# A change to a kernel

A Trainium2 kernel in raw Bass. Each change is traced through the code before it is run; then its result is given, and at the end why.

## The inputs

From the reference program:

~~~python
kernel_name = 'mk_prb_d2_jaxref_r8_0c3c84'
~~~

The reference program's inputs, by name, type and shape:

~~~text
L0_attn_x: float32 [8, 512, 128]
L0_attn_Q: float32 [64, 128, 16]
L0_attn_K: float32 [64, 128, 16]
L0_attn_V: float32 [64, 128, 16]
L0_attn_W: float32 [128, 64, 16]
L0_ffn_router_weight: float32 [32, 128]
L0_ffn_e_score_bias: float32 [32]
L0_ffn_gate_up_proj: float32 [32, 128, 128]
L0_ffn_down_proj: float32 [32, 128, 64]
L0_ffn_shared_gate_w: float32 [128, 128]
L0_ffn_shared_up_w: float32 [128, 128]
L0_ffn_shared_down_w: float32 [128, 128]
L1_attn_norm_w: float32 [128]
L1_attn_Wq: float32 [128, 128]
L1_attn_Wk: float32 [128, 64]
L1_attn_Wv: float32 [128, 64]
L1_attn_Wo: float32 [128, 128]
L1_attn_gate: float32 []
L1_attn_log_temperature: float32 []
L1_ffn_qweights: int32 [6, 128, 128]
L1_ffn_scales: float32 [6, 128, 8]
L1_ffn_biases: float32 [6, 128]
L1_ffn_lora_a: float32 [6, 32, 128]
L1_ffn_lora_b: float32 [6, 128, 32]
L1_ffn_ln_gamma: float32 [3, 128]
L1_ffn_ln_beta: float32 [3, 128]
~~~

## The kernel

This version passes the check below. Parts that the changes do not touch are left out, as marked.

~~~python
from contextlib import ExitStack
import concourse.bass as bass
from concourse import mybir
F32 = mybir.dt.float32
F32R = mybir.dt.float32r
BF16 = mybir.dt.bfloat16
I32 = mybir.dt.int32
U32 = mybir.dt.uint32
ACT = mybir.ActivationFunctionType
ALU = mybir.AluOpType
AX = mybir.AxisListType.X
P = 128
B, T, D = 8, 512, 128
# ... lines 14 to 16 left out
E, I, TOPK = 32, 64, 6
# ... lines 18 to 32 left out
G = 4
# ... lines 34 to 41 left out
TURNS = 5
VHALVES = H0 * DQ // 512
FILLS = TILES * VHALVES
RROWS = 3
# ... lines 46 to 62 left out
def build(nc, a, out_dram):
    with ExitStack() as ctx:
# ... lines 65 to 68 left out
        x_all = sb("x_all", [P, B, TILES, D])
# ... lines 70 to 122 left out
        rrow = sb("rrow", [P, RROWS, T])
# ... lines 124 to 140 left out
        acc_cols = rrow[:, 2, :]
        spread = crow[:, 0, :].rearrange("p (t d) -> p t d", d=D)
# ... lines 143 to 162 left out
        flat_rrow = rrow[:, :, :].rearrange("p n t -> p (n t)")
# ... lines 164 to 176 left out
        kn1 = [rows(room[g][:, 6 * T:7 * T]) for g in range(G)]
        y1t = [room[g][:, 7 * T:8 * T] for g in range(G)]
        QK = (H1 + KV1) * HD1
        sq1 = [rows(room[g][:, 6 * T:6 * T + TILES * QK]) for g in range(G)]
        psum = ctx.enter_context(nc.psum_tensor("psum", [P, 8, 512], F32))
        bank = [psum[:, i, :] for i in range(8)]
        TURN_BANK0 = [7, 2, 3, 5, 4]
        TURN_BANK0_FIRST = [6, 2, 3, 5, 4]
        def turn_bank(n, s):
            return bank[(TURN_BANK0 if n % PAIRS else TURN_BANK0_FIRST)[s]]
        def turn_bank1(k, s):
            if k == 2 * B - 1:
# ... lines 189 to 196 stand in the diff
        WEIGHTS_BANK = bank[6]
        UNIT_BANKS = [bank[0:2], bank[2:4]]
        def qk_banks(n):
            if n < ROUNDS0 and n % PAIRS < 3:
                return [(bank[4], bank[5]), (bank[6], bank[5]), (bank[7], bank[6])][n % PAIRS]
            if n >= ROUNDS0 and (n - ROUNDS0) % G == 1:
                return bank[4], bank[5]
            return bank[6], bank[7]
        VALUE_BANKS = [6, 4, 5]
        VALUE_BANK_FIRST = [2, 3, 4, 5, 4, 7, 4, 7]
        def value_bank(b, f):
            return bank[VALUE_BANKS[f % 3]] if b else bank[VALUE_BANK_FIRST[f]]
# ... lines 209 to 218 left out
        def copied1(n):
            return ROUNDS0 + n - n // G
# ... lines 221 to 276 left out
        pt1_ready = [sem(f"pt1_ready{s}") for s in range(TURNS)]
        spread_ready = sem("spread_ready")
        sums_turned = sem("sums_turned")
        rrow_ready = sem("rrow_ready")
# ... lines 281 to 284 left out
        y_divided = sem("y_divided")
# ... lines 286 to 291 left out
        y_ready = sem("y_ready")
# ... lines 293 to 303 left out
        acc_turned = sem("acc_turned")
        acc_done = sem("acc_done")
        x1_ready = sem("x1_ready")
        rows_done = sem("rows_done")
        rows_ready = sem("rows_ready")
        x1_var_ready = sem("x1_var_ready")
# ... lines 310 to 345 left out
        GROUPS = B // G
# ... lines 347 to 376 left out
        def _(sp):
            def load_x(b):
                sp.dma_start(x_all[:, b, :, :], x_v[b, :, :, :]).then_inc(x_loaded[b], 16)
            wqkv_v = a["wqkv"].rearrange("p (a b n) -> p a b n", a=3, n=P)
            half = TILES // 2
            sp.dma_start(x_all[:, 0, 0:half, :], x_v[0, :, 0:half, :]).then_inc(x_half_loaded, 16)
            sp.dma_start(x_all[:, 0, half:TILES, :], x_v[0, :, half:TILES, :]).then_inc(x_loaded[0], 16)
# ... lines 384 to 407 left out
            def spread_sums0(b, p):
                n = b * PAIRS + p
                if n >= RROWS:
                    sp.wait_ge(y_divided, n - RROWS + 1)
                for h in range(2):
                    sp.dma_start(rrow[h * DQ:(h + 1) * DQ, n % RROWS, :], sums[b, p, h, :].partition_broadcast(DQ)).then_inc(rrow0_loaded[n % RROWS], 16)
            for b in range(B):
# ... lines 415 to 428 left out
                if b == B - 2:
                    sp.wait_ge(hm_ready, (B - 1) * (UNITS - 1))
                    sp.wait_ge(y_divided, (B - 1) * PAIRS)
# ... lines 432 to 434 left out
            for b in range(B - 1):
                sp.wait_ge(rows_ready, b + 1)
                sp.dma_start(out_v[b, :, :, :], x_all[:, b, :, :]).then_inc(stored, 16)
            for half in range(2):
                t = slice(*LAST_TILES[half])
                sp.wait_ge(rows_ready, B + half)
                sp.dma_start(out_v[B - 1, :, t, :], x_all[:, B - 1, t, :]).then_inc(stored, 16)
            sp.wait_ge(stored, 16 * (B + 1))
        @block.gpsimd
        def _(pool):
# ... lines 445 to 469 left out
            def spread_sums1(n):
                pool.wait_ge(rinv_ready, ROUNDS0 + 2 * n + 2)
                if n:
                    pool.wait_ge(sums_turned, n)
                heads = rinv1[:, :].rearrange("p (h t) -> p t h", h=H1)
                pool.tensor_copy(spread[:, :, :].rearrange("p t (h m) -> p t h m", h=H1),
                                 heads.unsqueeze(3).to_broadcast([P, TILES, H1, HD1])).then_inc(spread_ready, 1)
            def divide_pair(b, p):
                n = b * PAIRS + p
                pool.wait_ge(rrow0_loaded[n % RROWS], 32 * (n // RROWS + 1))
                pool.wait_ge(y_ready, n + 1)
                pool.tensor_tensor(yt[:, p, :], yt[:, p, :], rrow[:, n % RROWS, :], ALU.mult).then_inc(y_divided, 1)
# ... lines 482 to 499 left out
            def split_w_out0():
                pool.wait_ge(w_out0_hi_ready, 1)
                setup.step(pool.tensor_scalar(w_out0[:, :, :], w_out0[:, :, :], OUT0, None, ALU.mult))
# ... lines 503 to 522 left out
            def second_layer_weights():
# ... lines 524 to 526 left out
                setup.step(pool.tensor_scalar(wf, wf, 1.0 / 7.5, -1.0, ALU.mult, ALU.add))
                pool.wait_ge(v_done, B * FILLS)
                pool.tensor_tensor(lin, wf, qs, ALU.mult).then_inc(wf_ready, 1)
            def inv_sqrt1(b):
                s = slice(b * TILES, (b + 1) * TILES)
                pool.wait_ge(x1_var_ready, b + 1)
                setup.step(pool.tensor_tensor(rstd[:, s], var[:, s], mhalf[:, s], ALU.pow))
                pool.tensor_tensor(nmr[:, s], nmean[:, s], rstd[:, s], ALU.mult)
                setup.step(pool.tensor_tensor(rsmall[:, 1, s], rstd[:, s], rstd[:, s], ALU.mult))
                setup.step(pool.tensor_tensor(rsmall[:, 1, s], rsmall[:, 1, s], mv[:, s, 1], ALU.mult))
                setup.step(pool.tensor_scalar(rsmall[:, 1, s], rsmall[:, 1, s], EPS_RMS, None, ALU.add))
                pool.tensor_tensor(rsmall[:, 0, s], rsmall[:, 1, s], mhalf[:, s], ALU.pow).then_inc(x1_rstd_ready, 1)
# ... lines 539 to 551 left out
            for b in range(B):
# ... lines 553 to 557 left out
                if 0 < b < B - 1:
                    inv_sqrt1(b - 1)
# ... lines 560 to 563 left out
            for q in range(GROUPS):
                n0 = q * G
                def inv_sqrt(k, g):
# ... lines 567 to 569 left out
                    pool.tensor_tensor(nmr[:, s], nmean[:, s], rstd[:, s], ALU.mult).then_inc(nmr_ready, 1)
                def add_rows1(g):
                    pool.wait_ge(tr1_done[g], q + 1)
                    pool.tensor_tensor(xn1[g], xn1[g], x_all[:, n0 + g, :, :], ALU.add).then_inc(xr_ready[g], 1)
# ... lines 574 to 577 left out
                def norm_qk(g):
                    pool.wait_ge(rn1_ready, 2 * (n0 + g) + 2)
                    rn = rn1[:, g, :].rearrange("p (t h) -> p t h", t=TILES)
                    setup.step(pool.tensor_tensor(rn[:, :, 0:H1], rn[:, :, 0:H1], temp1[:, 1:2].unsqueeze(1).to_broadcast([P, TILES, H1]), ALU.mult))
                    qv = qkv1[g][:, :, 0:H1 * HD1].rearrange("p t (h d) -> p t h d", d=HD1)
                    kv = qkv1[g][:, :, H1 * HD1:QK].rearrange("p t (h d) -> p t h d", d=HD1)
                    pool.tensor_tensor(qv, qv, rn[:, :, 0:H1].unsqueeze(3).to_broadcast([P, TILES, H1, HD1]), ALU.mult)
                    kn_v = kn1[g].rearrange("p t (h r d) -> p t h r d", r=H1 // KV1, d=HD1)
                    for r in range(H1 // KV1):
                        last = pool.tensor_tensor(kn_v[:, :, :, r, :], kv,
                                                  rn[:, :, H1:H1 + KV1].unsqueeze(3).to_broadcast([P, TILES, KV1, HD1]), ALU.mult)
                    last.then_inc(qkn_ready, 1)
                def norm_rows1(g):
                    s = slice((n0 + G + g) * TILES, (n0 + G + g + 1) * TILES)
                    x = xn1[g]
                    pool.wait_ge(rows_ready, n0 + g + 1)
                    pool.wait_ge(x1_rstd_ready, n0 + G + g + 1)
                    setup.step(pool.tensor_tensor(x, x_all[:, n0 + G + g, :, :], mv[:, s, 0].unsqueeze(2).to_broadcast([P, TILES, D]), ALU.subtract))
                    pool.tensor_tensor(x, x, rstd[:, s].unsqueeze(2).to_broadcast([P, TILES, D]), ALU.mult).then_inc(row1_ready[g], 1)
# ... lines 597 to 617 left out
                norm_qk(0)
                inv_sqrt(1, 2)
                inv_sqrt(1, 3)
                inv_norms(1, 0)
                add_rows1(3)
                inv_sqrt(2, 0)
                inv_sqrt(2, 1)
                inv_sqrt(2, 2)
                inv_sqrt(2, 3)
                inv_norms(1, 1)
                norm_qk(1)
                for g in range(2, G):
# ... lines 630 to 643 stand in the diff
        def _(act):
            def load_table(func):
                act.activation(table_out[:, :], mhalf[:, 0:1], func)
            act.wait_ge(pool_setup, 1)
            load_table(ACT.Exp)
            def high_wqkv(i):
                ab, pairs = WQKV_PIECES[i]
                act.wait_ge(wqkv_loaded[i], 16)
                act.activation(wqkv_hi[:, ab, pairs, :], wqkv_raw[:, ab, pairs, :], ACT.Copy).then_inc(wqkv_hi_ready, 1)
            high_wqkv(0)
            for half in range(2):
                c = slice(half * T // 2, (half + 1) * T // 2)
                act.wait_ge(tr_done, half + 1)
                act.activation(xt_hi[:, 0, c], bank[4 + half][:, 0:T // 2], ACT.Copy).then_inc(xt_hi_ready, 1)
            act.wait_ge(router_loaded, 16)
            act.activation(rw_hi, rw_raw, ACT.Copy).then_inc(rw_hi_ready, 1)
            high_wqkv(1)
            high_wqkv(2)
            def split_gu(k):
                u = GU_PIECES[k]
                act.wait_ge(gu_loaded, 16)
                act.activation(gu_hi[:, u, :], gu_raw[:, u, :], ACT.Copy).then_inc(gu_hi_ready, 1)
            def second_layer_weights():
                act.wait_ge(w_loaded, W_LOADS)
                act.activation(wqkv1[:, :], wqkv1[:, :], ACT.Copy, scale=norm_w[:, 0:1])
                act.activation(wo1[:, :], wo1[:, :], ACT.Copy, scale=gate1[:, 0:1]).then_inc(act_setup, 1)
# ... lines 670 to 672 left out
            def copy_xt(b):
                act.wait_ge(tr_done, b + 2)
                act.activation(xt_hi[:, b % 2, :], bank[4], ACT.Copy).then_inc(xt_hi_ready, 1)
# ... lines 676 to 691 left out
            def take_values(b, fills):
                for f in fills:
                    t, half = f // VHALVES, f % VHALVES
                    act.wait_ge(v_done, b * FILLS + f + 1)
                    act.activation(v_all[:, t, half * 512:(half + 1) * 512], value_bank(b, f), ACT.Copy).then_inc(v_taken, 1)
            def round_q(n, scale):
                act.wait_ge(qk_done, n * 2 + 1)
                act.activation(qk_hi[:, n % 2, 0, :], qk_banks(n)[0], ACT.Copy, scale=scale).then_inc(qk_hi_ready, 1)
            def round_k(n):
                act.wait_ge(qk_done, n * 2 + 2)
                act.activation(qk_hi[:, n % 2, 1, :], qk_banks(n)[1], ACT.Copy).then_inc(qk_hi_ready, 1)
            def take_tile1(rnd):
                act.wait_ge(turned, turn_count(rnd, 4))
                act.activation(pt[:, :, 0:2, 1, :], turn_bank(rnd, 4).rearrange("p (h j q) -> p h j q", h=2, q=P), ACT.Copy).then_inc(pt4_ready, 1)
# ... lines 706 to 710 left out
                    act.wait_ge(rinv_ready, ROUNDS0 + k - 1)
                for t in CHUNKS[c]:
                    w, o, s = P * (t + 1), SCORE_COL[t], slice(h * TILES + t, h * TILES + t + 1)
                    last = act.activation(probs[:, h * HALF + PROB[t]:h * HALF + PROB[t] + w], bank[score_bank1(k, c) + h][:, o:o + w],
                                          ACT.Exp, bias=mneg[:, s], accum_out=rsum[:, k % 2, s])
                last.then_inc(exp1_done[c][h], 1)
            def take_tile1_1(k):
                act.wait_ge(turned1[4], k + 1)
                act.activation(turned_rows1(k)[:, :, 0:2, 1, :], turn_bank1(k, 4).rearrange("p (h j q) -> p h j q", h=2, q=P), ACT.Copy).then_inc(pt1_ready[4], 1)
            def take_turned1(k, s):
                act.wait_ge(turned1[s], k + 1)
                act.activation(turned_rows1(k)[:, s % 2, :, 3 - s // 2, :], turn_bank1(k, s).rearrange("p (j q) -> p j q", q=P), ACT.Copy).then_inc(pt1_ready[s], 1)
# ... lines 723 to 729 stand in the diff
            def copy_y(n):
                act.wait_ge(y_done, n + 1)
                act.activation(yt[:, n % PAIRS, :], bank[6], ACT.Copy).then_inc(y_ready, 1)
            def high_rows(b, p):
                act.wait_ge(y_divided, b * PAIRS + p + 1)
                act.activation(yt_hi[p], yt[:, p, :], ACT.Copy).then_inc(yt_hi_ready, 1)
            def high_part(n, u):
                if u:
                    act.wait_ge(hm_ready, n // UNITS * (UNITS - 1) + u)
                else:
                    act.wait_ge(su_done, n + 1)
                if u >= 3:
                    act.wait_ge(down_done, n - 2)
                act.activation(hm_hi[u % 3], sg[u % 3], ACT.Copy).then_inc(hi_ready, 1)
            def copy_acc(b):
                act.wait_ge(acc_done, b + 1)
                act.activation(acc_cols, ACC, ACT.Copy).then_inc(acc_copied, 1)
# ... lines 747 to 751 left out
            def copy_combt(b):
                act.wait_ge(combt_done, b + 1)
                act.activation(combt, WEIGHTS_BANK[:, 0:P], ACT.Copy).then_inc(combt_ready, 1)
            def first_layer(b):
# ... lines 756 to 763 left out
                for p in range(PAIRS):
# ... lines 765 to 772 left out
                    elif b:
# ... lines 774 to 785 left out
                    if b == 0 and p >= PAIRS - len(DOWN_PIECES):
                        u = DOWN_PIECES[p - PAIRS + len(DOWN_PIECES)]
                        act.wait_ge(w_loaded, W_LOADS)
                        act.activation(down_hi[:, u, :], down_raw[:, u, :], ACT.Copy).then_inc(down_hi_ready, 1)
                    if b == 0 and p < len(GU_PIECES):
                        split_gu(p)
                    if b == 0 and p == len(GU_PIECES):
                        act.wait_ge(w_loaded, W_LOADS)
                        act.activation(w_out0_hi[:, :, :], w_out0[:, :, :], ACT.Copy, scale=OUT0).then_inc(w_out0_hi_ready, 1)
# ... lines 795 to 820 left out
            def take_ht(q, g, first=0):
                act.wait_ge(tr1_done[g], q + 1)
                act.activation(ht[g], bank[first + g], ACT.Copy).then_inc(ht_ready[g], 1)
            def norm_rows1(n0, g):
                act.wait_ge(x1_rstd_ready, n0 + g + 1)
                for t in range(TILES):
                    k = (n0 + g) * TILES + t
                    last = act.activation(xn1[g][:, t, :], x_all[:, n0 + g, t, :], ACT.Identity, scale=rstd[:, k:k + 1], bias=nmr[:, k:k + 1])
# ... lines 829 to 841 left out
            for q in range(GROUPS):
                n0 = q * G
                def take_qkv1(g):
# ... lines 845 to 847 left out
                    for t in range(TILES):
                        k = (n0 + g) * TILES + t
                        last = act.activation(qkv1[g][:, t, :], o[:, t * QKV1:(t + 1) * QKV1], ACT.Copy, scale=rsmall[:, 0, k:k + 1])
# ... lines 851 to 902 left out
                def copy_y1(g):
                    act.wait_ge(y_done, ROUNDS0 + n0 + g + 1)
                    act.activation(y1t[g], bank[6], ACT.Copy).then_inc(y_ready, 1)
                exps1(2 * n0, 0, 0)
                exps1(2 * n0, 0, 1)
                round_q(ROUNDS0 + n0 + 1, 1.0)
                round_k(ROUNDS0 + n0 + 1)
                exps1(2 * n0, 1, 1)
                exps1(2 * n0, 1, 0)
                for g in range(G):
                    ka = 2 * (n0 + g)
# ... lines 914 to 921 stand in the diff
                        exps1(ka, 1, 1)
                        exps1(ka, 1, 0)
                        exps1(ka, 2, 0)
                        exps1(ka, 2, 1)
                    exps1(kb, 0, 1)
                    exps1(kb, 0, 0)
                    if g == 0:
                        take_turned1(ka, 1)
                        take_turned1(ka, 2)
                        exps1(ka, 2, 0)
# ... lines 932 to 944 stand in the diff
                        exps1(kb + 1, 0, 0)
                        exps1(kb + 1, 0, 1)
                    if g + 2 < G:
                        round_q(ROUNDS0 + n0 + g + 2, 1.0)
                if q + 1 < GROUPS:
                    load_table(ACT.Gelu)
                    take_ht(q + 1, 0)
                take_tile1_1(2 * (n0 + G) - 1)
                if q + 1 == GROUPS:
                    first, second = (slice(lo * P, hi * P) for lo, hi in LAST_TILES)
                    act.wait_ge(y_done, ROUNDS0 + B)
                    act.activation(y1t[G - 1][:, first], LAST_Y_BANKS[0][:, first], ACT.Copy).then_inc(y_ready, 1)
                    act.wait_ge(sums_turned, B)
                    act.wait_ge(y_divided, ROUNDS0 + B - 1)
                    act.activation(rrow[:, 0, second], LAST_SUMS_BANKS[1][:, second], ACT.Copy).then_inc(rrow_ready, 1)
                    break
                take_sums1(n0 + G - 1)
                if q + 1 < GROUPS:
                    take_ht(q + 1, 1)
        @block.vector
        def _(dve):
            chain = Chain(dve, dve_chain, 0)
            def stats0(b):
                dve.wait_ge(x_loaded[b], 16)
                for t in range(TILES):
                    last = dve.bn_stats(stats[:, b * TILES + t, :], x_all[:, b, t, :])
# ... lines 971 to 977 left out
            def norm_tile(b, t, dst):
                return dve.tensor_scalar(dst[:, t, :], x_all[:, b, t, :], mv_b[:, b, t, 0:1], rstd_b[:, b, t:t + 1], ALU.subtract, ALU.mult)
# ... lines 980 to 1010 left out
            def route_probabilities(b):
# ... lines 1012 to 1016 left out
                chain.step(dve.tensor_tensor(rl[:, :, :], rexp[:, :, :], over_experts(ri), ALU.mult))
# ... lines 1018 to 1028 left out
            def route_weights(b):
# ... lines 1030 to 1032 left out
                chain.step(dve.tensor_tensor(comb[:, :, :], comb[:, :, :], rl[:, :, :], ALU.mult))
                chain.step(dve.tensor_reduce(sm, comb[:, :, :], AX, ALU.add))
                chain.step(dve.tensor_scalar(sm, sm, NORM_MIN, None, ALU.max))
            def route_divide():
                chain.step(dve.reciprocal(ri, sm))
                dve.tensor_tensor(comb_et, comb[:, :, :], over_experts(ri), ALU.mult).then_inc(comb_ready, 1)
            def route(b, p):
                if p == 1:
                    route_probabilities(b)
                if p == 2:
                    route_top()
                if p == 3:
                    route_mark()
                if p == 4:
                    route_weights(b)
                if p == 5:
                    route_divide()
                if p == 6 and b < B - 1:
# ... lines 1051 to 1058 stand in the diff
                                         ALU.mult, ALU.subtract).then_inc(qk_lo_ready, 1)
            def rest_k(n):
                dve.wait_ge(qk_hi_ready, n * 2 + 2)
                dve.tensor_tensor(qk_lo[:, n % 2, 1, :], qk_banks(n)[1], qk_hi[:, n % 2, 1, :].bitcast(F32), ALU.subtract).then_inc(qk_lo_ready, 1)
            def take_turned(rnd, steps):
                for s in steps:
                    dve.wait_ge(turned, turn_count(rnd, s))
                    dve.tensor_copy(pt[:, s % 2, :, 3 - s // 2, :], turn_bank(rnd, s).rearrange("p (j q) -> p j q", q=P)).then_inc(pt_ready, 1)
            mneg_h = mneg[:, :].rearrange("p (h t) -> p h t", h=2)
            def row_maxima(rnd, c):
                dve.wait_ge(scored, max_count(rnd, c))
                for t in CHUNKS[c]:
# ... lines 1071 to 1077 left out
            def take_turned1(k, steps):
                for s in steps:
                    dve.wait_ge(turned1[s], k + 1)
                    dve.tensor_copy(turned_rows1(k)[:, s % 2, :, 3 - s // 2, :], turn_bank1(k, s).rearrange("p (j q) -> p j q", q=P)).then_inc(pt1_ready[s], 1)
# ... lines 1082 to 1094 left out
            def first_variances(half):
                s = slice(half * TILES // 2, (half + 1) * TILES // 2)
                dve.wait_ge(x_loaded[0] if half else x_half_loaded, 16)
                for t in range(TILES)[s]:
                    last = dve.bn_stats(stats[:, t, :], x_all[:, 0, t, :])
# ... lines 1100 to 1127 left out
            def gate(n, u):
                dve.wait_ge(silu_done, n + 1)
                dve.tensor_tensor(sg[u % 3], sg[u % 3], UNIT_BANKS[u % 2][1], ALU.mult).then_inc(su_done, 1)
# ... lines 1131 to 1133 left out
            def hidden(b, u):
# ... lines 1135 to 1137 left out
                dve.tensor_tensor(sg[u % 3], sg[u % 3], crow[:, m % CROWS, :], ALU.mult).then_inc(hm_ready, 1)
            def add_rows(b):
                dve.wait_ge(acc_turned, b + 1)
                x = x_all[:, b, :, :].rearrange("p t d -> p (t d)")
                dve.tensor_tensor(x, x, rows_bank(b), ALU.add).then_inc(x1_ready, 1)
# ... lines 1143 to 1148 left out
            def first_layer(b):
# ... lines 1150 to 1159 left out
                        row_maxima(n + 1, 0)
                    route(b, p)
                    take_turned(n, range(3))
                    invert_sums(n)
                    if p < PAIRS - 2:
                        rest_q(n + 2, SCALE0)
                        rest_k(n + 2)
                    if p < PAIRS - 1:
                        take_turned(n, [3])
                    if p == PAIRS - 2 and b:
                        add_rows(b - 1)
                n = b * PAIRS + PAIRS - 1
# ... lines 1172 to 1178 stand in the diff
                        rest_q((b + 1) * PAIRS, SCALE0)
                        rest_k((b + 1) * PAIRS)
                    if u:
                        hidden(b, u)
                    if u and u - 1 not in POOL_LO:
                        low_part(b * UNITS + u - 1, u - 1)
                    if b < B - 1:
                        if u == NORM_AFTER:
                            norm_rows(b + 1, xn)
                    if b < B - 1:
                        if u == ROWS_AFTER:
                            split_xt(b + 1)
                        if u == LOGITS_AFTER:
                            take_logits(b + 1)
                    elif u == LORA_AFTER:
                        add_lora()
                low_part(b * UNITS + UNITS - 1, UNITS - 1)
            def add_row_stats(b, src):
                for t in range(TILES):
                    last = dve.bn_stats(stats[:, b * TILES + t, :], src[:, t, :])
                chain.step(last)
            def row_stats(b, src, out_sem):
                add_row_stats(b, src)
                sum_row_stats(b, out_sem)
            def sum_row_stats(b, out_sem):
                s = slice(b * TILES, (b + 1) * TILES)
                for t in range(TILES):
                    last = dve.bn_aggr(mv[:, b * TILES + t, :], stats[:, b * TILES + t, :])
                chain.step(last)
                dve.tensor_scalar(nmean[:, s], mv[:, s, 0], -1.0, None, ALU.mult)
                dve.tensor_scalar(var[:, s], mv[:, s, 1], EPS, None, ALU.add).then_inc(out_sem, 1)
            def norm_rows1(n0, g):
                dve.wait_ge(x1_rstd_ready, n0 + g + 1)
                for t in range(TILES):
                    k = (n0 + g) * TILES + t
                    last = dve.tensor_scalar(xn1[g][:, t, :], x_all[:, n0 + g, t, :], mv[:, k, 0:1], rstd[:, k:k + 1], ALU.subtract, ALU.mult)
# ... lines 1215 to 1217 left out
            def stats1(q, k, g):
                dve.wait_ge(lin_done, (q * BLOCKS + k) * G + g + 1)
                row_stats(q * G + g, rows(bank[g]), var1_ready)
# ... lines 1221 to 1223 left out
            for q in range(GROUPS):
                n0 = q * G
                def square_qk(g):
                    dve.wait_ge(qkv1_ready, n0 + g + 1)
                    chain.step(dve.tensor_tensor(sq1[g], qkv1[g][:, :, 0:QK], qkv1[g][:, :, 0:QK], ALU.mult))
# ... lines 1229 to 1264 left out
                add_hidden(1, 2)
                rest_k(ROUNDS0 + n0)
                add_hidden(1, 3)
                stats1(q, 2, 2)
                stats1(q, 2, 3)
                row_maxima1(2 * n0, 0)
                take_ffn(0)
                square_qk(3)
                take_ffn(1)
                sum_squares(3)
                take_ffn(2)
                row_maxima1(2 * n0, 1)
# ... lines 1277 to 1282 stand in the diff
                                      ALU.add).then_inc(rows_ready, 1)
                for g in range(G):
# ... lines 1285 to 1292 stand in the diff
                    if g:
                        row_maxima1(ka, 2)
# ... lines 1295 to 1304 stand in the diff
                    if g == 0:
                        for h in range(2):
                            dve.wait_ge(exp1_done[2][h], ka + 1)
# ... lines 1308 to 1314 stand in the diff
                        take_turned1(kb, [3])
                        add_attention(g - 1)
# ... lines 1317 to 1331 stand in the diff
                    y = y1t[G - 1]
                    dve.wait_ge(sums_turned, B)
# ... lines 1334 to 1340 stand in the diff
                        dve.tensor_tensor(x[:, c], LAST_ROWS_BANKS[half][:, c], past[:, c], ALU.add).then_inc(rows_ready, 1)
                    break
# ... lines 1343 to 1349 stand in the diff
                add_attention(G - 1)
                if q + 1 < GROUPS:
                    dve.wait_ge(rows_ready, n0 + G)
                    norm_rows1(n0 + G, G - 1)
                    stats1(q + 1, 0, 2)
        @block.tensor
        def _(pe):
            mm = nc.tensor.matmul
            K = dict(skip_group_check=True)
            def transpose_rows(dst, src):
                for t in range(TILES):
                    last = nc.tensor.transpose(dst[:, t * P:(t + 1) * P], src[:, t, :], ident[:, :])
                return last
# ... lines 1363 to 1367 left out
            def add_lora():
                pe.wait_ge(lora_loaded, 16 * len(lora_loads))
                pe.wait_ge(rinv0_copied, B)
                pe.wait_ge(y_ready, ROUNDS0)
# ... lines 1372 to 1381 left out
            def project_values(b, fills):
                for f in fills:
# ... lines 1384 to 1391 left out
                    elif f >= 3:
                        pe.wait_ge(v_taken, b * FILLS + f - 2)
                    elif f:
# ... lines 1395 to 1442 left out
            def turn1(k, s):
                blocks(turn_bank1(k, s), s).then_inc(turned1[s], 1)
            def turn_blocks(rnd, s):
                blocks(turn_bank(rnd, s), s).then_inc(turned, 1)
            def blocks(dst, s):
                part = [(s % 2, 3, j) for j in range(4)] if s < 2 else [(s % 2, 2, j) for j in range(3)] + [(s % 2, 0, 0)]
                if s == 4:
                    part = [(h, 1, j) for h in range(2) for j in range(2)]
                for i, (h, t, j) in enumerate(part):
                    v = h * HALF + PROB[t] + j * P
                    last = nc.tensor.transpose(dst[:, i * P:(i + 1) * P], probs[:, v:v + P], ident[:, :])
# ... lines 1454 to 1460 stand in the diff
                nc.tensor.transpose(SUMS[0:PAIRS * 2 * TILES, 0:P], rinv0[:, :], ident[:, :]).then_inc(rinv0_turned, 1)
            def weigh_values(Y, heads, m):
                for k in range(TILES):
                    first = max(k, 1)
                    for i, (rows_t, v) in enumerate(heads):
                        c = i * m
                        last = mm(Y[c:c + m, first * P:T], v(k), rows_t[:, k, first:TILES, :].rearrange("p t q -> p (t q)"),
                                  start=(k == 0), stop=(k == TILES - 1), tile_position=(0, c), **K)
                for i, (rows_t, v) in enumerate(heads):
                    c = i * m
                    last = mm(Y[c:c + m, 0:P], v(0), rows_t[:, 3, 2, :], start=False, stop=True, tile_position=(0, c), **K)
# ... lines 1472 to 1500 left out
            def project_last_out(i):
                pe.wait_ge(w_out0_whole, 1)
                pe.wait_ge(y_divided, (B - 1) * PAIRS + 2 * i + 2)
# ... lines 1504 to 1568 left out
            def slot(n):
# ... lines 1570 to 1578 left out
                elif b:
                    project_out(b - 1, 2)
                    project_out(b - 1, 3).then_inc(acc_done, 1)
                if p == PAIRS - 1:
                    if b:
                        pe.wait_ge(x1_ready, b)
# ... lines 1585 to 1588 left out
                if p < PAIRS - 2:
                    if p:
                        pe.wait_ge(y_ready, n)
# ... lines 1592 to 1596 left out
                else:
                    pe.wait_ge(y_ready, n)
# ... lines 1599 to 1620 left out
            def units(b):
# ... lines 1622 to 1630 left out
                pe.wait_ge(y_ready, n)
                weigh_pair(n)
                turn_sums0(b)
                for u in range(2, UNITS):
                    project_unit(b, u)
                    if b < B - 1:
# ... lines 1637 to 1640 left out
                        if u == QK_AFTER:
                            pe.wait_ge(y_ready, n + 1)
# ... lines 1643 to 1646 left out
                    elif u == LORA_AFTER:
                        add_lora()
                    elif u in TURN1_AFTER:
# ... lines 1650 to 1705 left out
            for q in range(GROUPS):
# ... lines 1707 to 1712 left out
                def weigh_batch(g):
                    v1 = (H1 + KV1) * HD1
                    for s in range(TURNS):
                        pe.wait_ge(pt1_ready[s], 2 * (n0 + g) + 2)
# ... lines 1717 to 1727 left out
                def project_qkv(g):
# ... lines 1729 to 1731 left out
                    elif q == 0:
                        pe.wait_ge(acc_copied, B)
                    else:
                        pe.wait_ge(y_divided, ROUNDS0 + n0)
                        pe.wait_ge(rows_ready, n0 - 1)
                    o = psum[:, 6:8, :].rearrange("p b n -> p (b n)")
                    for t in range(TILES):
                        last = mm(o[:, t * QKV1:(t + 1) * QKV1], ht[g][:, t * P:(t + 1) * P], wqkv1[:, :], start=True, stop=True)
                    last.then_inc(qkv1_done, 1)
                def turn_norm(k, g):
                    if g > 1:
                        pe.wait_ge(gt_ready, (q * BLOCKS + k) * G + g - 1)
# ... lines 1744 to 1750 stand in the diff
                    last.then_inc(znt_done, 1)
                def lin_out(k, g):
                    pe.wait_ge(gt_ready, (q * BLOCKS + k) * G + g + 1)
                    mm(bank[g], lin[:, 2 * k + 1, :], gt[g], start=True, stop=True).then_inc(f_done, 1)
                def last_out(g, half):
                    pe.wait_ge(gt_ready, (q * BLOCKS + BLOCKS - 1) * G + g + 1)
                    if half == 0:
                        mm(ffn_bank(g), bias_on[0:96, :], bias_bf[0:96, NLIN - 1, :].unsqueeze(1).to_broadcast([96, TILES, D]), start=True, stop=False, **K)
                    for t in range(half * TILES // 2, (half + 1) * TILES // 2):
                        c = slice(t * P, (t + 1) * P)
                        mm(ffn_bank(g)[:, c], ht[g][:, c], ident[:, :], is_transpose=True, start=False, stop=False, **K)
                        last = mm(ffn_bank(g)[:, c], gt[g][:, c], lin[:, NLIN - 1, :], start=False, stop=True, **K)
# ... lines 1763 to 1795 left out
                pe.wait_ge(qkv1_ready, n0 + G)
                turn_q(0)
                if q == 0:
                    turn_acc(B - 1)
                lin_in(q, 2, 0)
                lin_out(1, 1)
                turn_norm(1, 2)
                if q == 0:
                    pe.wait_ge(x1_ready, B)
                turn_k(0)
                lin_in(q, 2, 1)
                turn_norm(1, 3)
# ... lines 1808 to 1814 stand in the diff
                        last = mm(rows1_bank(g)[:, c], y1t[g][:, c], wo1[:, :], start=True, stop=True)
                    last.then_inc(rows_done, 1)
                def last_rows(half):
                    pe.wait_ge(y_divided, ROUNDS0 + B + half)
                    lo, hi = LAST_TILES[half]
                    for t in range(lo, hi):
                        c = slice(t * P, (t + 1) * P)
                        last = mm(LAST_ROWS_BANKS[half][:, c], y1t[G - 1][:, c], wo1[:, :], start=True, stop=True)
# ... lines 1823 to 1829 stand in the diff
                    pe.wait_ge(pt1_ready[0], k + 1)
                    pe.wait_ge(pt1_ready[1], k + 1)
                    weigh_tile(0, 3, range(0, 2))
                    pe.wait_ge(exp1_done[1][1], k + 1)
                    turn1(k, 3)
                    for h in range(2):
                        pe.wait_ge(exp1_done[2][h], k + 1)
                    turn1(k, 4)
                    weigh_tile(0, 3, range(2, 4))
                    pe.wait_ge(pt1_ready[2], k + 1)
                    pe.wait_ge(pt1_ready[3], k + 1)
# ... lines 1841 to 1843 left out
                    for half, (lo, hi) in enumerate(LAST_TILES):
                        for t in range(lo, hi):
                            last = nc.tensor.transpose(LAST_SUMS_BANKS[half][:, t * P:(t + 1) * P], spread[:, t, :], ident[:, :])
                    last.then_inc(sums_turned, 1)
                    pe.wait_ge(pt1_ready[4], k + 1)
# ... lines 1849 to 1874 left out
                def first_pair(k):
# ... lines 1876 to 1889 left out
                    pe.wait_ge(pt1_ready[0], k + 1)
                    pe.wait_ge(pt1_ready[1], k + 1)
                    tile_products1(k, 2, 1)
                    masks1(k, 2).then_inc(scored1[2], 1)
                def even_pair(k, g):
                    pe.wait_ge(pt1_ready[1], k)
                    pe.wait_ge(pt1_ready[3], k)
# ... lines 1897 to 1900 left out
                    pe.wait_ge(pt1_ready[2], k)
                    pe.wait_ge(pt1_ready[4], k)
# ... lines 1903 to 1906 left out
                        pe.wait_ge(qk_lo_ready, (ROUNDS0 + n0 + g + 1) * 2 + 1)
                    weigh_batch(g - 1)
                    pe.wait_ge(exp1_done[1][1], k + 1)
                    turn1(k, 1)
                    if g + 1 < G:
                        pe.wait_ge(qk_lo_ready, (ROUNDS0 + n0 + g + 1) * 2 + 2)
                    else:
                        pe.wait_ge(rows_ready, n0 + g - 1)
                    turn1(k, 3)
                    pe.wait_ge(exp1_done[1][0], k + 1)
                    turn1(k, 0)
# ... lines 1918 to 1924 stand in the diff
                        pe.wait_ge(pt1_ready[1], k)
                    else:
                        for h in range(2):
                            pe.wait_ge(exp1_done[0][h], k + 1)
                    masks1(k, 1, True)
                    if g + 1 < G:
                        pe.wait_ge(qk_lo_ready, (ROUNDS0 + n0 + g + 1) * 2 + 2)
                        if g:
                            for h in range(2):
                                pe.wait_ge(exp1_done[0][h], k + 1)
                        else:
                            pe.wait_ge(pt1_ready[2], k)
                            pe.wait_ge(pt1_ready[3], k)
                        products_beside(k).then_inc(scored1[1], 1)
                    else:
# ... lines 1940 to 1949 stand in the diff
                    tile_products1(k, 2, 1)
                    masks1(k, 2).then_inc(scored1[2], 1)
# ... lines 1952 to 1958 stand in the diff
                        turn1(k - 1, 4)
                    for h in range(2):
                        pe.wait_ge(exp1_done[0][h], k + 1)
                    turn1(k, 0)
# ... lines 1963 to 1978 stand in the diff
                        else:
                            pe.wait_ge(pt1_ready[4], k)
                        turn_k(g + 2)
                    for h in range(2):
                        pe.wait_ge(exp1_done[2][h], k + 1)
                    turn1(k, 4)
                    turn1(k, 2)
                for g in range(G):
                    k = 2 * (n0 + g)
                    if g:
                        even_pair(k, g)
                    else:
                        first_pair(k)
                    odd_pair(k + 1, g)
                if q + 1 < GROUPS:
# ... lines 1994 to 2000 stand in the diff
                weigh_batch(G - 1)
                turn_rows(q + 1, 2)
                lin_in(q + 1, 0, 1)
                output_rows(G - 1)
                lin_in(q + 1, 0, 2)
def kernel(**inputs):
    import numpy as _np
    import concourse.bacc as _bacc
    from concourse import mybir as _mybir
    from concourse.bass_utils import run_bass_kernel_spmd as _run
    g = {k: _np.asarray(v) for k, v in inputs.items()}
# ... lines 2012 to 2050 left out
~~~

## The check

Each version is built for the chip and then run in the instruction-level simulator with its race detector on. The run must end, and the outputs must be finite and agree with the reference within bounds. A version can fail by a data race, a semaphore race, a deadlock, NaN or inf, wrong values, a read of memory that it has not written, or a refusal by the build. The simulator fills memory that was never written with NaN and refuses most reads of bytes that still belong to an earlier tile. The race detector takes semaphore waits and drains, with what follows from them, as order. Queue order serves between TensorE's matmuls and transposes, except in the row-tile case below; on another engine it does not order a compute instruction's write after an earlier compute instruction's read, whatever the distance. It also counts as data races, when nothing orders them, two engines on one PSUM bank and 32-partition quadrant, reads included; two matmuls from different row tiles of one tiling mode into one bank and quadrant; and two Pool instructions in which different Q7 cores both read or both write the same 16 partitions, the cores being counted from each operand's start partition. A wait on an engine's compute instruction covers its earlier compute instructions. Most reads of SBUF or PSUM bytes last written under another tensor's name are refused, padding included.

## Change 1, to the kernel above

~~~diff
--- before.py
+++ after.py
@@ -189,8 +189,9 @@
                 return bank[[6, 0, 1, 2, 3][s]]
             if k % 2:
                 return bank[[6, 2, 4, 3, 5][s]]
-            return bank[([2, 3, 4, 7, 7] if k % (2 * G) else [6, 7, 0, 1, 7])[s]]
+            return bank[([2, 3, 4, 7, 6] if k % (2 * G) else [6, 7, 0, 1, 7])[s]]
         SUMS = bank[5]
+        SUMS1 = bank[7]
         ACC = bank[7]
         def rows_bank(b):
             return bank[7]
@@ -630,14 +631,11 @@
                     inv_norms(g, 0)
                     inv_norms(g, 1)
                     norm_qk(g)
+                if q + 1 < GROUPS:
+                    inv_sqrt1(B - 2)
+                    inv_sqrt1(B - 1)
                 for g in range(G):
                     spread_sums1(n0 + g)
-                    if q == 0 and 0 < g < G - 1:
-                        inv_sqrt1(B - 3 + g)
-                    if g < G - 1:
-                        pool.wait_ge(rrow_ready, n0 + g + 1)
-                        pool.wait_ge(y_ready, copied1(n0 + g + 1))
-                        pool.tensor_tensor(y1t[g], y1t[g], rrow[:, 0, :], ALU.mult).then_inc(y_divided, 1)
                     if q + 1 < GROUPS and g:
                         norm_rows1(g - 1)
         @block.scalar
@@ -723,7 +721,7 @@
             def take_sums1(n):
                 act.wait_ge(sums_turned, n + 1)
                 act.wait_ge(y_divided, ROUNDS0 + n)
-                act.activation(rrow[:, 0, :], SUMS, ACT.Copy).then_inc(rrow_ready, 1)
+                act.activation(rrow[:, 0, :], SUMS1, ACT.Copy).then_inc(rrow_ready, 1)
             def take_sums0(b):
                 act.wait_ge(rinv0_turned, b + 1)
                 act.activation(rinv0_rows, SUMS[0:PAIRS * 2 * TILES, 0:P], ACT.Copy).then_inc(rinv0_copied, 1)
@@ -914,8 +912,6 @@
                     kb = ka + 1
                     if g:
                         take_tile1_1(ka - 1)
-                        if q == 0 and g > 1:
-                            take_turned1(ka - 1, 2)
                         if g + 1 < G:
                             round_k(ROUNDS0 + n0 + g + 1)
                     if g:
@@ -932,13 +928,16 @@
                         exps1(ka, 2, 1)
                     if g:
                         copy_y1(g - 1)
-                        take_sums1(n0 + g - 1)
-                    if g:
+                        take_turned1(ka, 2)
                         take_tile1_1(ka)
                     exps1(kb, 1, 0)
+                    if kb == 2 * B - 1:
+                        take_turned1(kb, 0)
                     exps1(kb, 1, 1)
                     if g == 0:
                         take_tile1_1(ka)
+                    elif kb < 2 * B - 1:
+                        take_turned1(kb, 0)
                     exps1(kb, 2, 0)
                     exps1(kb, 2, 1)
                     if g + 1 < G:
@@ -1051,8 +1050,9 @@
                     stats0(b + 1)
                 if p == 7 and b < B - 1:
                     variances0(b + 1)
-                    if b:
-                        add_row_stats(b - 1, x_all[:, b - 1, :, :])
+                if p == 7 and b:
+                    dve.wait_ge(x1_ready, b)
+                    add_row_stats(b - 1, x_all[:, b - 1, :, :])
             def rest_q(n, scale):
                 dve.wait_ge(qk_hi_ready, n * 2 + 1)
                 dve.scalar_tensor_tensor(qk_lo[:, n % 2, 0, :], qk_banks(n)[0], scale, qk_hi[:, n % 2, 0, :].bitcast(F32),
@@ -1172,7 +1172,7 @@
                 for u in range(UNITS):
                     if u == 0:
                         take_turned(n, [3])
-                        if 0 < b < B - 1:
+                        if b:
                             sum_row_stats(b - 1, x1_var_ready)
                     gate(b * UNITS + u, u)
                     if b < B - 1 and u == QK_AFTER + 1:
@@ -1277,6 +1277,10 @@
                 rest_q(ROUNDS0 + n0 + 1, 1.0)
                 row_maxima1(2 * n0 + 1, 0)
                 rest_k(ROUNDS0 + n0 + 1)
+                def divide(g, n0=n0):
+                    dve.wait_ge(sums_turned, n0 + g + 1)
+                    dve.wait_ge(y_ready, copied1(n0 + g + 1))
+                    dve.tensor_tensor(y1t[g], y1t[g], SUMS1, ALU.mult).then_inc(y_divided, 1)
                 def add_attention(g, n0=n0):
                     dve.wait_ge(rows_done, n0 + g + 1)
                     dve.tensor_tensor(x_all[:, n0 + g, :, :].rearrange("p t d -> p (t d)"), rows1_bank(g), xn1[g].rearrange("p t d -> p (t d)"),
@@ -1285,8 +1289,7 @@
                     ka = 2 * (n0 + g)
                     kb = ka + 1
                     if g:
-                        if q or g == 1:
-                            take_turned1(ka - 1, [2])
+                        take_turned1(ka - 1, [2])
                         if g + 1 < G:
                             rest_q(ROUNDS0 + n0 + g + 1, 1.0)
                         row_maxima1(ka, 1)
@@ -1295,10 +1298,13 @@
                         if g + 1 < G:
                             rest_k(ROUNDS0 + n0 + g + 1)
                         row_maxima1(kb, 0)
-                        take_turned1(ka, [1, 0, 2, 3])
+                        take_turned1(ka, [1, 0, 3])
                         invert_sums1(ka)
                     else:
                         take_turned1(ka, [0, 3])
+                        if q == 0:
+                            dve.wait_ge(x1_ready, B)
+                            add_row_stats(B - 1, x_all[:, B - 1, :, :])
                         take_ffn(G - 1)
                         row_maxima1(ka, 2)
                     row_maxima1(kb, 1)
@@ -1308,7 +1314,9 @@
                     row_maxima1(kb, 2)
                     if g == 0:
                         invert_sums1(ka)
-                    take_turned1(kb, [0])
+                        take_turned1(kb, [0])
+                    else:
+                        divide(g - 1)
                     if kb == 2 * B - 1:
                         take_turned1(kb, [1, 2])
                         invert_sums1(kb)
@@ -1317,15 +1325,15 @@
                         break
                     if g + 1 < G:
                         row_maxima1(kb + 1, 0)
-                    if g:
+                    if g == 1:
                         add_attention(g - 1)
                     take_turned1(kb, [1])
+                    if q == 0 and g == 0:
+                        sum_row_stats(B - 1, x1_var_ready)
                     invert_sums1(kb)
                     take_turned1(kb, [3])
-                    if q == 0 and 0 < g < G - 1:
-                        b = B - 3 + g
-                        dve.wait_ge(x1_ready, b + 1)
-                        row_stats(b, x_all[:, b, :, :], x1_var_ready)
+                    if g > 1:
+                        add_attention(g - 1)
                 if q + 1 == GROUPS:
                     x, past = (v.rearrange("p t d -> p (t d)") for v in (x_all[:, B - 1, :, :], xn1[G - 1]))
                     cols = [slice(lo * P, hi * P) for lo, hi in LAST_TILES]
@@ -1334,7 +1342,7 @@
                     dve.wait_ge(y_ready, copied1(B) + 1)
                     dve.tensor_tensor(y[:, cols[0]], y[:, cols[0]], LAST_SUMS_BANKS[0][:, cols[0]], ALU.mult).then_inc(y_divided, 1)
                     dve.wait_ge(y_done, ROUNDS0 + B + 1)
-                    dve.wait_ge(rrow_ready, B)
+                    dve.wait_ge(rrow_ready, GROUPS)
                     dve.tensor_tensor(y[:, cols[1]], LAST_Y_BANKS[1][:, cols[1]], rrow[:, 0, cols[1]], ALU.mult).then_inc(y_divided, 1)
                     for half, c in enumerate(cols):
                         dve.wait_ge(rows_done, n0 + G + half)
@@ -1343,7 +1351,7 @@
                 take_turned1(2 * (n0 + G) - 1, [2])
                 stats1(q + 1, 0, 0)
                 dve.wait_ge(y_done, ROUNDS0 + n0 + G)
-                dve.wait_ge(rrow_ready, n0 + G)
+                dve.wait_ge(rrow_ready, q + 1)
                 dve.tensor_tensor(y1t[G - 1], bank[6], rrow[:, 0, :], ALU.mult).then_inc(y_divided, 1)
                 if q + 1 < GROUPS:
                     stats1(q + 1, 0, 1)
@@ -1454,7 +1462,7 @@
                 return last
             def turn_sums1(n):
                 pe.wait_ge(spread_ready, n + 1)
-                transpose_rows(SUMS, spread).then_inc(sums_turned, 1)
+                transpose_rows(SUMS1, spread).then_inc(sums_turned, 1)
             def turn_sums0(b):
                 pe.wait_ge(rinv_ready, (b + 1) * PAIRS)
                 pe.wait_ge(pt_ready, (b + 1) * PAIRS * (TURNS - 1))
@@ -1744,7 +1752,7 @@
                     elif k:
                         pe.wait_ge(gt_ready, (q * BLOCKS + k - 1) * G + g + 3)
                     elif q and g:
-                        pe.wait_ge(rrow_ready, n0)
+                        pe.wait_ge(rrow_ready, q)
                     for t in range(TILES):
                         pe.wait_ge(zn_ready, ((q * BLOCKS + k) * G + g) * TILES + t + 1)
                         last = nc.tensor.transpose(bank[4 + g % 2][:, t * P:(t + 1) * P], zn[g][:, t, :], ident[:, :])
@@ -1808,7 +1816,6 @@
                 lin_out(1, 2)
                 lin_out(1, 3)
                 def output_rows(g, n0=n0):
-                    pe.wait_ge(rrow_ready, n0 + g + 1)
                     pe.wait_ge(y_divided, ROUNDS0 + n0 + g + 1)
                     for t in range(TILES):
                         c = slice(t * P, (t + 1) * P)
@@ -1823,7 +1830,6 @@
                     last.then_inc(rows_done, 1)
                 def finish(k):
                     turn1(k, 1)
-                    pe.wait_ge(pt1_ready[4], k)
                     output_rows(G - 2)
                     pe.wait_ge(exp1_done[1][0], k + 1)
                     turn1(k, 2)
@@ -1918,7 +1924,6 @@
                     for h in range(2):
                         pe.wait_ge(exp1_done[2][h], k + 1)
                     turn1(k, 2)
-                    turn_sums1(n0 + g - 1)
                 def odd_pair(k, g):
                     if g:
                         pe.wait_ge(pt1_ready[0], k)
@@ -1940,10 +1945,9 @@
                         tile_products1(k, 1, 2)
                         tile_products1(k, 1, 0).then_inc(scored1[1], 1)
                     if g:
-                        pe.wait_ge(pt1_ready[3], k)
+                        pe.wait_ge(y_ready, copied1(n0 + g))
                         turn1(k - 1, 4)
                         pe.wait_ge(pt1_ready[2], k)
-                        pe.wait_ge(rrow_ready, n0 + g)
                     else:
                         pe.wait_ge(qk_lo_ready, (ROUNDS0 + n0 + 1) * 2 + 2)
                         pe.wait_ge(ffn_ready, n0 + G)
@@ -1952,7 +1956,9 @@
                     if g + 1 < G:
                         masks1(k + 1, 0).then_inc(scored1[0], 1)
                     if g:
-                        pe.wait_ge(y_ready, copied1(n0 + g - 1))
+                        pe.wait_ge(pt1_ready[3], k)
+                        turn_sums1(n0 + g - 1)
+                        pe.wait_ge(pt1_ready[4], k)
                     else:
                         for h in range(2):
                             pe.wait_ge(exp1_done[2][h], k)
@@ -1963,16 +1969,17 @@
                     if k == 2 * B - 1:
                         finish(k)
                         return
-                    if g:
-                        pe.wait_ge(pt1_ready[4], k)
-                        output_rows(g - 1)
                     pe.wait_ge(exp1_done[1][0], k + 1)
                     turn1(k, 1)
+                    if g == 1:
+                        output_rows(g - 1)
                     if g + 2 < G:
                         pe.wait_ge(pt1_ready[0], k + 1)
                         turn_q(g + 2)
                     pe.wait_ge(exp1_done[1][1], k + 1)
                     turn1(k, 3)
+                    if g > 1:
+                        output_rows(g - 1)
                     if g + 2 < G:
                         if g:
                             pe.wait_ge(rows_ready, n0 + g)
@@ -1994,7 +2001,7 @@
                     turn_rows(q + 1, 0)
                 if q + 1 == GROUPS:
                     break
-                pe.wait_ge(pt1_ready[4], 2 * (n0 + G))
+                pe.wait_ge(rows_ready, n0 + G - 1)
                 turn_sums1(n0 + G - 1)
                 turn_rows(q + 1, 1)
                 lin_in(q + 1, 0, 0)
~~~

### Trace

1. Hunks in order.
- `turn_bank1`: even k, not first of a group, slot 4 moves from bank 7 to bank 6; new `SUMS1 = bank[7]`.
- Pool: `inv_sqrt1(6)` and `(7)` move ahead of the g loop; the `rrow` multiply into `y1t` goes.
- ACT: `take_sums1` reads bank 7 and only runs for the last g of a group; `take_turned1(ka, 2)` and `(kb, 0)` join; `take_turned1(ka - 1, 2)` goes.
- DVE: row statistics of batch 6 in the first layer, of batch 7 at q=0, g=0; new `divide`; slots 2 and 0 handed to ACT; `add_attention` moves; `rrow_ready` counts become `q + 1` and `GROUPS`.
- PE: `turn_sums1` writes bank 7 and moves from `even_pair` to `odd_pair`; several waits go; `output_rows` moves later.

2. Statistics counts. `sum_row_stats(b - 1, x1_var_ready)` now runs for b=1..7, seven increments, and batch 7 gives the eighth. Pool's first loop takes batches 0..5 (`0 < b < B - 1`), then 6 and 7, waiting for 7 and 8. Does batch 7 read finished rows? `dve.wait_ge(x1_ready, B)` stands before its `bn_stats`, and PE already needs `x1_ready` B before `turn_k(0)`. For batch 6, `dve.wait_ge(x1_ready, b)` with b=7 follows `add_rows(6)` at p=6. Slots 24..31 of `stats`, `mv` and `var` are not those that `stats1(0, ...)` uses (0..15). Both DVE passes are chained before `bn_aggr`.

3. Can Pool's earlier `inv_sqrt1(7)` lock? It needs DVE to reach `sum_row_stats(B - 1, ...)` at g=0, just before `invert_sums1(kb)`. `spread_sums1(0)` waits for `ROUNDS0 + 2`, that same invert, so Pool had nothing to give before then. PE calls `turn_sums1(0)` only at g=1. No cycle.

4. `y_ready` and `y_divided`. `copied1(n) = ROUNDS0 + n - n // G`: divide(0), (1), (2) at q=0 wait for 65, 66, 67, and at q=1 for 68, 69, 70, matching three `copy_y1` per group. `y_divided` had 64 Pool increments in layer one; DVE now makes all the rest, 65..67, then 68 from the last-of-group product, 69..71 at q=1, then 72 and 73. Layer-one waits end at 64 and PE meets that before layer-two attention. Every waiter's number fits: ACT's `ROUNDS0 + n` for n=3 is 67, and `ROUNDS0 + B - 1` is 71.

5. `rrow_ready`: one per group, so 1 at q=0 and 2 at the end. `q + 1` at q=0 is 1, `GROUPS` is 2, `turn_norm` at q=1 waits 1. No waiter keeps the old scale among the printed lines. The final write of `rrow[:, 0, second]` waits y_divided 71, after the DVE product (68) that read the earlier values.

6. Bank 6, middle trip q=0, g=2, ka=4, kb=5. `weigh_batch(1)` fills bank 6 and ACT's `copy_y1(1)` reads it. Can `turn1(4, 4)` overwrite it early? PE has `pe.wait_ge(y_ready, copied1(n0 + g))`, 66, before it. ACT then reads bank 6 in `take_tile1_1(4)`; the next write, `turn1(5, 0)`, comes after `pe.wait_ge(pt1_ready[4], k)` with k=5, which that copy raises. ACT reads again in `take_turned1(5, 0)`; `weigh_batch(2)` waits every `pt1_ready[s]` up to 6. At g=1 the next writer is `turn_q(3)`, behind `pt1_ready[0], k + 1`. Bank 6 is ordered throughout.

7. Bank 7, same trip. `turn1(4, 3)` is read by DVE; `pe.wait_ge(pt1_ready[3], k)` stands before `turn_sums1(1)`. DVE `divide(1)` reads bank 7 after `sums_turned` 2. The bank of `output_rows` is left out; even if it is bank 7, `y_divided` 66 orders its write after the divide. At g=1 `turn_k(3)` waits `rows_ready` 1, which follows divide(0). At g=3 `turn1(6, 3)` waits `rows_ready` 2. The group tail waits `rows_ready, n0 + G - 1` = 3 before `turn_sums1(3)`. ACT reads it in `take_sums1(3)`; project_qkv at q=1 waits y_divided 68, downstream of that copy.

8. Does removing `rrow_ready, n0 + g` in `odd_pair` expose bank 5? It covered ACT's read of `SUMS` there. No layer-two `turn_sums1` uses bank 5 now. The remaining occupant, odd slot 4, is behind `weigh_batch`'s `pt1_ready[4]`. The tail's removed `pt1_ready[4], 2 * (n0 + G)` likewise guarded bank 5, and `weigh_batch(G - 1)` still waits for it.

9. Mixed increments of `pt1_ready`. Slot 0: ka by DVE, kb by ACT for g>0. PE waits `pt1_ready[0], k` before `turn1(k, 0)` for kb, and `weigh_batch` before the next ka. Slot 2: ka by ACT, kb by DVE; `pt1_ready[2], k` precedes `turn1(k, 2)`. Each pair of increments is ordered. At kb=15, slots 1 and 2 are DVE, slot 0 ACT; same waits.

10. `probs` reuse. `exps1(kb, 2, ...)` overwrites tile 1, read by `turn1(ka, 4)`. PE issues that transpose before `scored1[2]` of kb, and the maxima the exponentials need follow that increment; the Trainium skill has matmuls complete in program order. Chunk 1 comes after all even turns likewise. For chunk 0 of kb+1, half 0, ACT itself waited `turned1[0]` in `take_turned1(kb, 0)` for g>0. The waits inside `exps1` (706 to 710) are partly left out, and half 1 does not change.

11. Deadlock walk, g=1, kb=3. PE: `y_ready` 65 (ACT has it after `exps1(kb, 0, ...)`), turn 4, `pt1_ready[2]` (ACT), scores, `pt1_ready[3]` (DVE, before its kb chunk 1 maxima), `turn_sums1(0)`, `pt1_ready[4]`, turn 0, `exp1_done[1][0]`, turn 1, then `output_rows(0)` needing y_divided 65. DVE gets to `divide(0)` after `row_maxima1(kb, 2)`, whose scores PE has issued. `add_attention(0)` then waits rows_done 1, which PE gives without DVE's later slots 1 and 3. At g=2, `output_rows(1)` comes after turn 3 and DVE asks for slots 1 and 3 first. It matches. At kb=15, ACT takes slot 0 before `exps1(kb, 1, 1)`; PE gives turn 0 after chunk 0 only, and `finish` gets divide(2) before DVE asks for slot 1. All of it advances.

12. Operands: `divide` has one PSUM input on VectorE, fp32, SBUF output; Pool loses work and touches no PSUM.

13. Weighing: no fault found. The riskiest access is `divide` reading bank 7, shared with turned tiles and possibly output rows; `dve.wait_ge(sums_turned, n0 + g + 1)` and the `y_divided` wait in `output_rows` close it. The left-out waits in `exps1` and `invert_sums1` remain the doubt. The forecast is a pass.

Verdict before the run: it passes the check (chance of passing: 77 in 100).

### Result

The version passed the check.

## Why change 1 passed

A near version failed with a data race:

~~~text
RaceCondition: Single-core race (core 0)
READ(x_all) without proper synchronization with prior op WRITE(x_all) which is DVE instruction #1342, but this READ is only synchronized with DVE instructions through #1341.
Prior Instruction I-7479 : DVE TensorTensor wait:S[acc_turned]>=7 out=[dt.float32@x_all_set+3072:[[4096, 128], [1, 512]]] in=[dt.float32@x_all_set+3072:[[4096, 128], [1, 512]], dt.float32@psum_set+3584:[[4096, 128], [1, 512]]] op=AluOpType.add  update:S[x1_ready]++1
Current Instruction I-7485 : DVE BNStats out=[dt.float32@stats_set+144:[[192, 128], [1, 6]]] in=[dt.float32@x_all_set+3072:[[4096, 128], [1, 128]]] 
~~~

From that version to this one:

~~~diff
--- before.py
+++ after.py
@@ -1052,4 +1052,5 @@
                     variances0(b + 1)
                 if p == 7 and b:
+                    dve.wait_ge(x1_ready, b)
                     add_row_stats(b - 1, x_all[:, b - 1, :, :])
             def rest_q(n, scale):
~~~

The easiest place to break is the new early read of batch 6. `if p == PAIRS - 2 and b:` runs `add_rows(b - 1)`, which writes `x_all` in place on the Vector engine. `if p == 7 and b:` then reads the same rows with `bn_stats`, also on the Vector engine.

The near version lacks only `dve.wait_ge(x1_ready, b)`. Its message names DVE #1342, the `TensorTensor` with `S[acc_turned]>=7` and `S[x1_ready]++1`, against a BNStats at `x_all_set+3072`. That is 6·512, batch 6, and `stats_set+144` is 24·6, slot 24. So the trip is b=7. The read was synchronized only through #1341, one instruction short. With b=7 the wait asks for 7, which the add for batch 6 itself supplies, so its rows have landed.

At b=7 `variances0(b + 1)` is skipped by `b < B - 1`. Likely its waits ordered the earlier trips, but its body is left out. Before the change, batch 6's statistics ran in layer two behind `dve.wait_ge(x1_ready, b + 1)`.

The rule comes from the message and from the Trainium skill's VectorE page: the DRAIN does not make a same-engine read after write safe. No chip run is shown.

The trace in hindsight. Step 2 decided it: it put `dve.wait_ge(x1_ready, b)` with b=7 after `add_rows(6)`, exactly the line the near version lacked. Step 13 ranked `divide` on bank 7 as riskiest and passed over this read.

Step 8 is false in "The remaining occupant, odd slot 4": `qk_banks` also returns `bank[4], bank[5]` when `(n - ROUNDS0) % G == 1`, and `turn_norm` writes `bank[4 + g % 2]`.

Step 4's 64 rests on left-out definitions of `PAIRS` and `ROUNDS0`. Step 10 rests on the left-out `CHUNKS` and part of `exps1`. Its "PE issues that transpose before `scored1[2]` of kb" is false at g=0, where `odd_pair` calls `turn1(k - 1, 4)` after `masks1(k, 2).then_inc(scored1[2], 1)`; there ACT's `take_tile1_1(ka)`, which waits for `turned1[4]`, stands before `exps1(kb, 2, 0)`. Its "Chunk 1 comes after all even turns likewise" is false too: PE raises `scored1[1]` of kb before `turn1(ka, 4)`, and only for g>0 does `take_tile1_1(ka)` precede `exps1(kb, 1, 0)`. Step 7 left the bank of `output_rows` open. The pass settles those doubts for the simulator's run only.

To carry over. When an in-place update and a later read of the same rows on the Vector engine are brought closer together, look for a semaphore wait that covers the writer itself. Check the last trip separately where a guard such as `b < B - 1` skips work between them.
